# Separate completion semaphores for the two halves of the broadcast `rho` row loads in a four-layer graph attention kernel

A Trainium2 kernel in raw Bass, reviewed for correctness before it was run.

## The reference

~~~python
import numpy as np
import jax
import jax.numpy as jnp
def _softmax(x, axis=-1):
    return jax.nn.softmax(x, axis=axis)
def _gelu(x):
    return jax.nn.gelu(x, approximate=True)
def _silu(x):
    return jax.nn.silu(x)
def _sigmoid(x):
    return jax.nn.sigmoid(x)
def _layernorm(x, axis=-1, eps=1e-05):
    m = jnp.mean(x, axis=axis, keepdims=True)
    v = jnp.var(x, axis=axis, keepdims=True)
    return (x - m) / jnp.sqrt(v + eps)
def _scatter_add(tgt, idx, src, axis=0):
    return tgt.at[idx].add(src)
def _segment_sum(src, seg, n):
    return jax.ops.segment_sum(src, seg, n)
kernel_name = 'mk_adj_preln_d4_adj_r2_61ffff'
def setup_inputs(seed: int=0):
    np.random.seed(seed)
    _w = jnp.asarray
    def _rec_inputs():
        import jax
        import jax.numpy as jnp
        _gk = jax.random.key(seed)
        x = -0.000929 + 1 * jax.random.normal(jax.random.fold_in(_gk, 1), (2048, 128), jnp.float32)
        _a = jax.random.bernoulli(jax.random.fold_in(_gk, 2), 0.0078125, (2048, 2048))
        adj = _a.astype(jnp.int32)
        return (x, adj)
    x, adj = _rec_inputs()
    def _L0_gnn_setup():
        import jax, jax.numpy as jnp
        import numpy as np
        N, F_IN, NHID, NHEADS, OUTDIM = (2048, 128, 128, 8, 128)
        ALPHA = 0.2
        NEG = -9000000000000000.0
        def _gat(x, adj, W_heads, a1, a2, W_out, b_out):
            Wh = jnp.einsum('nf,hfd->hnd', x, W_heads)
            s1 = jnp.einsum('hnd,hd->hn', Wh, a1)
            s2 = jnp.einsum('hnd,hd->hn', Wh, a2)
            e = s1[:, :, None] + s2[:, None, :]
            e = jnp.where(e > 0, e, ALPHA * e)
            e = jnp.where(adj[None, :, :] > 0, e, NEG)
            att = jax.nn.softmax(e, axis=-1)
            hp = jnp.einsum('hnm,hmd->hnd', att, Wh)
            hp = jax.nn.elu(hp)
            feat = jnp.transpose(hp, (1, 0, 2)).reshape(N, NHEADS * NHID)
            return feat @ W_out + b_out
        key = jax.random.key(seed)
        ks = jax.random.split(key, 7)
        x = jax.random.normal(ks[0], (N, F_IN), jnp.float32)
        adj = jax.random.randint(ks[1], (N, N), 0, 2, jnp.int32)
        W_heads = jax.random.normal(ks[2], (NHEADS, F_IN, NHID), jnp.float32) * (1.414 / np.sqrt(F_IN))
        a1 = jax.random.normal(ks[3], (NHEADS, NHID), jnp.float32) * 0.1
        a2 = jax.random.normal(ks[4], (NHEADS, NHID), jnp.float32) * 0.1
        W_out = jax.random.normal(ks[5], (NHID * NHEADS, OUTDIM), jnp.float32) * (1.0 / np.sqrt(NHID * NHEADS))
        b_out = jnp.zeros((OUTDIM,), jnp.float32)
        return {'x': x, 'adj': adj, 'W_heads': W_heads, 'a1': a1, 'a2': a2, 'W_out': W_out, 'b_out': b_out}
    _L0_gnn_all = _L0_gnn_setup()
    _L0_gnn_in = {k: v for k, v in _L0_gnn_all.items() if k in ('W_heads', 'a1', 'a2', 'W_out', 'b_out')}
    del _L0_gnn_all
    def _L1_gnn_setup():
        import jax, jax.numpy as jnp
        import numpy as np
        N_NODES = 4096
        IN_F = 128
        OUT_F = 128
        ALPHA = 0.2
        key = jax.random.key(seed)
        k1, k2, k3, k4 = jax.random.split(key, 4)
        X = jax.random.normal(k1, (N_NODES, IN_F), dtype=jnp.float32)
        A = jax.random.randint(k2, (N_NODES, N_NODES), 0, 2, dtype=jnp.int32)
        W = jax.random.normal(k3, (OUT_F, IN_F), dtype=jnp.float32) * (1.0 / np.sqrt(IN_F))
        r = jax.random.normal(k4, (2 * OUT_F, 1), dtype=jnp.float32)
        return {'X': X, 'A': A, 'W': W, 'r': r}
    _L1_gnn_all = _L1_gnn_setup()
    _L1_gnn_in = {k: v for k, v in _L1_gnn_all.items() if k in ('W', 'r')}
    del _L1_gnn_all
    def _L2_gnn_setup():
        import jax, jax.numpy as jnp
        import numpy as np
        N = 4096
        IN_F = 128
        OUT_F = 128
        ALPHA = 0.2
        NEG_INF = -1000000000000.0
        def _xavier(key, shape, gain=1.414):
            fan_in, fan_out = (shape[0], shape[1])
            bound = gain * np.sqrt(6.0 / (fan_in + fan_out))
            return jax.random.uniform(key, shape, jnp.float32, -bound, bound)
        key = jax.random.key(seed)
        k1, k2, k3, k4 = jax.random.split(key, 4)
        inp = jax.random.normal(k1, (N, IN_F), jnp.float32)
        adj = jax.random.randint(k2, (N, N), 0, 2, jnp.int32)
        W = _xavier(k3, (IN_F, OUT_F))
        a = _xavier(k4, (2 * OUT_F, 1))
        return {'inp': inp, 'adj': adj, 'W': W, 'a': a}
    _L2_gnn_all = _L2_gnn_setup()
    _L2_gnn_in = {k: v for k, v in _L2_gnn_all.items() if k in ('W', 'a')}
    del _L2_gnn_all
    def _L3_gnn_setup():
        import jax, jax.numpy as jnp
        import numpy as np
        ALPHA = 0.2
        NEG_INF = -9000000000000000.0
        key = jax.random.key(seed)
        k1, k2, k3, k4 = jax.random.split(key, 4)
        N, F_in, F_out = (4096, 128, 128)
        x = jax.random.normal(k1, (N, F_in), dtype=jnp.float32)
        adj = jax.random.randint(k2, (N, N), 0, 2, dtype=jnp.int32)
        W = jax.random.normal(k3, (F_in, F_out), dtype=jnp.float32) * (1.0 / np.sqrt(F_in))
        a = jax.random.normal(k4, (2 * F_out, 1), dtype=jnp.float32) * 0.05
        return {'x': x, 'adj': adj, 'W': W, 'a': a}
    _L3_gnn_all = _L3_gnn_setup()
    _L3_gnn_in = {k: v for k, v in _L3_gnn_all.items() if k in ('W', 'a')}
    del _L3_gnn_all
    return {'x': x, 'adj': adj, 'L0_gnn_W_heads': _L0_gnn_in['W_heads'], 'L0_gnn_a1': _L0_gnn_in['a1'], 'L0_gnn_a2': _L0_gnn_in['a2'], 'L0_gnn_W_out': _L0_gnn_in['W_out'], 'L0_gnn_b_out': _L0_gnn_in['b_out'], 'L1_gnn_W': _L1_gnn_in['W'], 'L1_gnn_r': _L1_gnn_in['r'], 'L2_gnn_W': _L2_gnn_in['W'], 'L2_gnn_a': _L2_gnn_in['a'], 'L3_gnn_W': _L3_gnn_in['W'], 'L3_gnn_a': _L3_gnn_in['a']}
def reference(x, adj, L0_gnn_W_heads, L0_gnn_a1, L0_gnn_a2, L0_gnn_W_out, L0_gnn_b_out, L1_gnn_W, L1_gnn_r, L2_gnn_W, L2_gnn_a, L3_gnn_W, L3_gnn_a):
    import jax
    import jax.numpy as jnp
    def _L0_gnn_ref(x, adj, W_heads, a1, a2, W_out, b_out):
        import jax, jax.numpy as jnp
        import numpy as np
        N, F_IN, NHID, NHEADS, OUTDIM = (2048, 128, 128, 8, 128)
        ALPHA = 0.2
        NEG = -9000000000000000.0
        def _gat(x, adj, W_heads, a1, a2, W_out, b_out):
            Wh = jnp.einsum('nf,hfd->hnd', x, W_heads)
            s1 = jnp.einsum('hnd,hd->hn', Wh, a1)
            s2 = jnp.einsum('hnd,hd->hn', Wh, a2)
            e = s1[:, :, None] + s2[:, None, :]
            e = jnp.where(e > 0, e, ALPHA * e)
            e = jnp.where(adj[None, :, :] > 0, e, NEG)
            att = jax.nn.softmax(e, axis=-1)
            hp = jnp.einsum('hnm,hmd->hnd', att, Wh)
            hp = jax.nn.elu(hp)
            feat = jnp.transpose(hp, (1, 0, 2)).reshape(N, NHEADS * NHID)
            return feat @ W_out + b_out
        return _gat(x, adj, W_heads, a1, a2, W_out, b_out)
    def _L1_gnn_ref(X, A, W, r):
        import jax, jax.numpy as jnp
        import numpy as np
        N_NODES = 4096
        IN_F = 128
        OUT_F = 128
        ALPHA = 0.2
        Wh = X @ W.T
        F_out = Wh.shape[-1]
        r_src = r[:F_out, 0]
        r_dst = r[F_out:, 0]
        s_i = Wh @ r_src
        s_j = Wh @ r_dst
        e = s_i[:, None] + s_j[None, :]
        e = jnp.where(e >= 0, e, ALPHA * e)
        e = jnp.where(A == 0, -jnp.inf, e)
        attention = jax.nn.softmax(e, axis=1)
        output = attention @ Wh
        return jax.nn.gelu(output, approximate=False)
    def _L2_gnn_ref(inp, adj, W, a):
        import jax, jax.numpy as jnp
        import numpy as np
        N = 4096
        IN_F = 128
        OUT_F = 128
        ALPHA = 0.2
        NEG_INF = -1000000000000.0
        def _xavier(key, shape, gain=1.414):
            fan_in, fan_out = (shape[0], shape[1])
            bound = gain * np.sqrt(6.0 / (fan_in + fan_out))
            return jax.random.uniform(key, shape, jnp.float32, -bound, bound)
        h = inp @ W
        a1 = a[:OUT_F, 0]
        a2 = a[OUT_F:, 0]
        s1 = h @ a1
        s2 = h @ a2
        e = jax.nn.leaky_relu(s1[:, None] + s2[None, :], negative_slope=ALPHA)
        att = jnp.where(adj > 0, e, NEG_INF)
        att = jax.nn.softmax(att, axis=1)
        h_prime = att @ h
        return jax.nn.elu(h_prime)
    def _L3_gnn_ref(x, adj, W, a):
        import jax, jax.numpy as jnp
        import numpy as np
        ALPHA = 0.2
        NEG_INF = -9000000000000000.0
        h = x @ W
        F_out = h.shape[1]
        a1 = a[:F_out, 0]
        a2 = a[F_out:, 0]
        s1 = h @ a1
        s2 = h @ a2
        e = jax.nn.leaky_relu(s1[:, None] + s2[None, :], negative_slope=ALPHA)
        scores = jnp.where(adj > 0, e, NEG_INF)
        attention = jax.nn.softmax(scores, axis=1)
        h_prime = attention @ h
        return jax.nn.elu(h_prime)
    h = jnp.maximum(_layernorm(x, axis=-1), 0.0)
    x = x + _L0_gnn_ref(h, adj, L0_gnn_W_heads, L0_gnn_a1, L0_gnn_a2, L0_gnn_W_out, L0_gnn_b_out)
    h = jnp.maximum(_layernorm(x, axis=-1), 0.0)
    x = x + _L1_gnn_ref(h, adj, L1_gnn_W, L1_gnn_r)
    h = jnp.maximum(_layernorm(x, axis=-1), 0.0)
    x = x + _L2_gnn_ref(h, adj, L2_gnn_W, L2_gnn_a)
    h = jnp.maximum(_layernorm(x, axis=-1), 0.0)
    x = x + _L3_gnn_ref(h, adj, L3_gnn_W, L3_gnn_a)
    return x
_drawn_inputs = setup_inputs
def setup_inputs(seed=0):
    import zlib
    import numpy as np
    out = dict(_drawn_inputs(seed))
    spreads = {'L0_gnn_b_out': (0.0, 0.1)}
    factors = {'L3_gnn_a': 3.9}
    for name, (base, spread) in spreads.items():
        noise = np.random.default_rng([zlib.crc32(name.encode()), seed]).standard_normal(out[name].shape)
        drawn = base * np.exp(spread * noise) if base else spread * noise
        out[name] = jnp.asarray(drawn.astype(out[name].dtype))
    for name, factor in factors.items():
        out[name] = (out[name] * factor).astype(out[name].dtype)
    return out
~~~

## The kernel before

This version failed with a semaphore race:

~~~text
SemaphoreRace: DVE (I-2539) waits for semaphore $127 rho_in >= 16, which can be met by Pool (I-199) (incremented it to 16) and also by Pool (I-200) (incremented it to 32): on hardware the wait may pass after either.
~~~

~~~python
import concourse.bass as bass
from concourse import mybir
from contextlib import ExitStack
def gat_stack(nc, x, adj_t, w0, a1, a2, w_out, b_out, w1_t, r1, w2, av2, w3, av3, out):
    fp32, bf16, i32 = mybir.dt.float32, mybir.dt.bfloat16, mybir.dt.int32
    ALU, ACT, AX = mybir.AluOpType, mybir.ActivationFunctionType, mybir.AxisListType
    N, D = x.shape
    H = w0.shape[0]
    P = 128
    NT = N // P
    CH = N // 2
    NK = CH // P
    VW = D + 1
    RING = 4
    PER_BANK = 512 // VW
    NB = -(-NK // PER_BANK)
    STAGE = 4
    ALPHA, EPS = 0.2, 1e-5
    U1, U2 = 2 * H, 2 * H + 2
    ctx = ExitStack()
    with ctx:
        def sb(name, shape, dt=fp32):
            return ctx.enter_context(nc.sbuf_tensor(name, shape, dt))
        def sem(name):
            return ctx.enter_context(nc.semaphore(name))
        adjT = sb("adjT", [P, NT, N], bf16)
        stage = sb("stage", [P, STAGE, CH], i32)
        probs = sb("probs", [P, RING, CH])
        rho = sb("rho", [P, N])
        rho_rows = sb("rho_rows", [H, N])
        V = sb("V", [P, NT, VW])
        X = sb("X", [P, NT, D])
        hT = sb("hT", [P, N])
        rows = sb("rows", [P, 2, NK, D])
        hpT = sb("hpT", [P, NK, P])
        W0 = sb("W0", [P, H, D])
        Wout = sb("Wout", [P, H, D])
        WL = sb("WL", [P, 3, D])
        a_rep = sb("a_rep", [P, 2, H * D])
        al_rep = sb("al_rep", [P, 3, 2, D])
        wa0 = sb("wa0", [P, 2, H])
        waL = sb("waL", [P, 3, 2])
        wa_now = sb("wa_now", [P, 2])
        bias_rep = sb("bias_rep", [P, D])
        mean_w = sb("mean_w", [P, H * D])
        ident = sb("ident", [P, P])
        stats = sb("stats", [P, NK, 6])
        mv = sb("mv", [P, NK, 2])
        nwt = sb("nwt", [P, 4, NK])
        seed = sb("seed", [P, NK], i32)
        hsum = sb("hsum", [P, 4])
        hmean = sb("hmean", [P, 2])
        cmax = sb("cmax", [P, H])
        c_row = sb("c_row", [H, 1])
        c_rep = sb("c_rep", [P, H])
        d_all = sb("d_all", [P, H, NT])
        t_all = sb("t_all", [P, H, NT])
        v_all = sb("v_all", [P, H, NT])
        t_now = sb("t_now", [P, NT])
        v_now = sb("v_now", [P, NT])
        den = sb("den", [P, 4, NK])
        rho_dram = nc.dram_tensor("rho_dram", (H, N), fp32, kind="Internal").ap()
        acc = ctx.enter_context(nc.psum_tensor("acc", [P, 2, NB, 512], fp32))
        side = ctx.enter_context(nc.psum_tensor("side", [P, 2, 512], fp32))
        score_bank = acc[:, 1, 2, :]
        s1_banks = [acc[:, 1, 0, :], acc[:, 1, 1, :], side[:, 0, :], side[:, 1, :]]
        x_in = sem("x_in")
        w_in = sem("w_in")
        adj_in = [sem(f"adj_in{s}") for s in range(STAGE)]
        ident_zero = sem("ident_zero")
        ident_ready = sem("ident_ready")
        adj_ready = sem("adj_ready")
        wa_ready = sem("wa_ready")
        dve_step = sem("dve_step")
        act_step = sem("act_step")
        norm_ready = sem("norm_ready")
        h_ready = sem("h_ready")
        hT_psum = sem("hT_psum")
        hT_ready = sem("hT_ready")
        s2_psum = sem("s2_psum")
        cmax_ready = sem("cmax_ready")
        cmaxT_psum = sem("cmaxT_psum")
        c_row_ready = sem("c_row_ready")
        c_psum = sem("c_psum")
        d_ready = sem("d_ready")
        tv_ready = sem("tv_ready")
        s1_psum = sem("s1_psum")
        r_ready = sem("r_ready")
        rho_ready = sem("rho_ready")
        rho_stored = sem("rho_stored")
        rho_in = sem("rho_in")
        hmean_ready = sem("hmean_ready")
        meanw_psum = sem("meanw_psum")
        meanw_ready = sem("meanw_ready")
        wh_psum = sem("wh_psum")
        v_ready = sem("v_ready")
        probs_ready = sem("probs_ready")
        summed = sem("summed")
        rden_ready = sem("rden_ready")
        rows_copied = sem("rows_copied")
        rows_fixed = sem("rows_fixed")
        act_ready = sem("act_ready")
        elu_ready = sem("elu_ready")
        hpT_psum = sem("hpT_psum")
        hpT_ready = sem("hpT_ready")
        proj_psum = sem("proj_psum")
        x_added = sem("x_added")
        out_done = sem("out_done")
        block = ctx.enter_context(nc.Block())
        x_v = x.rearrange("(t p) d -> p t d", p=P)
        out_v = out.rearrange("(t p) d -> p t d", p=P)
        def group(c, k):
            return acc[:, c, k // PER_BANK, (k % PER_BANK) * VW:(k % PER_BANK) * VW + VW]
        @block.sync
        def _(sp):
            for c in range(2):
                sp.dma_start(X[:, c * NK:(c + 1) * NK, :], x_v[:, c * NK:(c + 1) * NK, :]).then_inc(x_in, 16)
            sp.dma_start(W0[:, :, :], w0.rearrange("h f d -> f h d")).then_inc(w_in, 16)
            sp.dma_start(Wout[:, :, :], w_out.rearrange("(h d) o -> d h o", h=H)).then_inc(w_in, 16)
            for l, w in enumerate((w1_t, w2, w3)):
                sp.dma_start(WL[:, l, :], w).then_inc(w_in, 16)
            for s, a in enumerate((a1, a2)):
                sp.dma_start(a_rep[:, s, :], a.rearrange("(o h) d -> o (h d)", o=1).to_broadcast([P, H * D])).then_inc(w_in, 16)
            for l, a in enumerate((r1, av2, av3)):
                sp.dma_start(al_rep[:, l, :, :].rearrange("p s d -> p (s d)"),
                             a.rearrange("k o -> o k").to_broadcast([P, 2 * D])).then_inc(w_in, 16)
            sp.dma_start(bias_rep[:, :], b_out.rearrange("(o d) -> o d", o=1).to_broadcast([P, D])).then_inc(w_in, 16)
            for n in range(2 * NT):
                c, j = n // NT, n % NT
                if n >= STAGE:
                    sp.wait_ge(adj_ready, n - STAGE + 1)
                sp.dma_start(stage[:, n % STAGE, :], adj_t[j * P:(j + 1) * P, c * CH:(c + 1) * CH]).then_inc(adj_in[n % STAGE], 16)
        @block.gpsimd
        def _(pool):
            nc.gpsimd.memset(ident[:, :], 0.0).then_inc(ident_zero, 1)
            pool.wait_ge(ident_zero, 1)
            nc.gpsimd.affine_select(out=ident[:, :], in_=ident[:, :], compare_op=ALU.not_equal, fill=1.0,
                                    base=0, pattern=[[-1, P]], channel_multiplier=1).then_inc(ident_ready, 1)
            for n in range(2 * NT):
                c, j = n // NT, n % NT
                pool.wait_ge(adj_in[n % STAGE], 16 * (n // STAGE + 1))
                nc.gpsimd.tensor_scalar(adjT[:, j, c * CH:(c + 1) * CH], stage[:, n % STAGE, :], 1.0, 0.0,
                                        ALU.min, ALU.max).then_inc(adj_ready, 1)
            pool.wait_ge(rho_ready, 4)
            pool.dma_start(rho_dram[:, :], rho_rows[:, :]).then_inc(rho_stored, 16)
            pool.wait_ge(rho_stored, 16)
            def load_rho(h, c):
                pool.dma_start(rho[:, c * CH:(c + 1) * CH],
                               rho_dram[bass.ds(h, 1), c * CH:(c + 1) * CH].to_broadcast([P, CH])).then_inc(rho_in, 16)
            load_rho(0, 0)
            load_rho(0, 1)
            with pool.Fori(0, H - 1) as h:
                for c in range(2):
                    pool.wait_ge(probs_ready, h * (2 * NT) + (c + 1) * NT)
                    load_rho(h + 1, c)
        @block.tensor
        def _(pe):
            def prologue(n, heads, wa_s1, wa_s2, w_cols, mean):
                if heads > 1:
                    pe.wait_ge(ident_ready, 1)
                for r in range(4):
                    c = r // 2
                    pe.wait_ge(h_ready, n * 2 + c + 1)
                    if r >= 2:
                        pe.wait_ge(hT_ready, n * 4 + r - 1)
                    for k in range(4):
                        last = nc.tensor.transpose(side[:, r % 2, k * P:(k + 1) * P],
                                                   rows[:, c, (r % 2) * 4 + k, :], ident[:, :])
                    last.then_inc(hT_psum, 1)
                pe.wait_ge(hT_ready, n * 4 + 4)
                pe.wait_ge(wa_ready, n + 1)
                for j in range(NT):
                    last = nc.tensor.matmul(score_bank[:, j * heads:(j + 1) * heads], hT[:, j * P:(j + 1) * P],
                                            wa_s2, start=True, stop=True)
                last.then_inc(s2_psum, 1)
                for k in range(4):
                    last = nc.tensor.matmul(s1_banks[k][0:wa_s1.shape[1], :], wa_s1, hT[:, k * 512:(k + 1) * 512],
                                            start=True, stop=True)
                    last.then_inc(s1_psum, 1)
                pe.wait_ge(cmax_ready, n + 1)
                nc.tensor.transpose(score_bank[0:heads, 256:256 + P], cmax[:, 0:heads], ident[:, :]).then_inc(cmaxT_psum, 1)
                pe.wait_ge(c_row_ready, n + 1)
                nc.tensor.matmul(score_bank[:, 384:384 + heads], c_row[0:heads, 0:1].to_broadcast([heads, P]),
                                 ident[0:heads, 0:heads], start=True, stop=True).then_inc(c_psum, 1)
                if mean:
                    pe.wait_ge(hmean_ready, n + 1)
                    pe.wait_ge(r_ready, n * 4 + 4)
                    for k in range(-(-heads * D // 512)):
                        cols = min(512, heads * D)
                        last = nc.tensor.matmul(s1_banks[k][:, 0:cols], hmean[:, 1:2].to_broadcast([P, P]),
                                                w_cols[:, k * cols:(k + 1) * cols], start=True, stop=True)
                    last.then_inc(meanw_psum, 1)
            def project(q, w, before):
                for g in range(4):
                    if g < 2:
                        before()
                    else:
                        pe.wait_ge(v_ready, q * 4 + g - 1)
                    for k in range(4):
                        j = 4 * g + k
                        last = nc.tensor.matmul(side[:, g % 2, k * D:(k + 1) * D], hT[:, j * P:(j + 1) * P], w,
                                                start=True, stop=True)
                    last.then_inc(wh_psum, 1)
            def unit(u, c, q, aside=None):
                for j in range(NT):
                    if j == 0 and not (isinstance(u, int) and u < 2):
                        pe.wait_ge(rows_copied, u - 1)
                    if c == 0 and j % 4 == 0:
                        pe.wait_ge(v_ready, q * 4 + j // 4 + 1)
                    pe.wait_ge(probs_ready, u * NT + j + 1)
                    for k in range(NK):
                        last = nc.tensor.matmul(group(c, k), probs[:, j % RING, k * P:(k + 1) * P], V[:, j, :],
                                                start=(j == 0 and k % PER_BANK == 0), stop=(j == NT - 1),
                                                skip_group_check=True)
                    last.then_inc(summed, 1)
                    if aside is not None and j == 8:
                        pe.wait_ge(v_ready, q * 4 + 4)
                        transpose_rows(u - 1)
                    if aside is not None and j == 11:
                        out_projection(u - 1, aside)
            def transpose_rows(u):
                pe.wait_ge(elu_ready, u + 1)
                if not (isinstance(u, int) and u == 0):
                    pe.wait_ge(x_added, 2 * u)
                for b in range(2):
                    for k in range(4):
                        last = nc.tensor.transpose(side[:, b, k * P:(k + 1) * P], rows[:, 0, 4 * b + k, :], ident[:, :])
                    last.then_inc(hpT_psum, 1)
            def out_projection(u, w):
                for b in range(2):
                    pe.wait_ge(hpT_ready, 2 * u + b + 1)
                    for k in range(4):
                        last = nc.tensor.matmul(side[:, b, k * D:(k + 1) * D], hpT[:, 4 * b + k, :], w,
                                                start=True, stop=True)
                    last.then_inc(proj_psum, 1)
            pe.wait_ge(w_in, 11 * 16)
            prologue(0, H, wa0[:, 0, :], wa0[:, 1, :], W0[:, :, :].rearrange("p h d -> p (h d)"), True)
            project(0, W0[:, 0, :], lambda: pe.wait_ge(meanw_ready, 1))
            unit(0, 0, 0)
            with pe.Fori(0, H - 1) as h:
                unit(2 * h + 1, 1, h, aside=Wout[:, bass.ds(h, 1), :].rearrange("p a d -> p (a d)"))
                project(h + 1, W0[:, bass.ds(h + 1, 1), :].rearrange("p a d -> p (a d)"),
                        lambda: pe.wait_ge(x_added, 4 * h + 2))
                unit(2 * h + 2, 0, h + 1, aside=Wout[:, bass.ds(h, 1), :].rearrange("p a d -> p (a d)"))
            unit(2 * H - 1, 1, H - 1, aside=Wout[:, H - 1, :])
            transpose_rows(2 * H - 1)
            out_projection(2 * H - 1, Wout[:, H - 1, :])
            wa_rep = wa_now[:, 0:1].to_broadcast([P, P])
            prologue(1, 1, wa_rep, wa_now[:, 1:2], None, False)
            project(H, WL[:, 0, :], lambda: pe.wait_ge(r_ready, 8))
            unit(U1, 0, H)
            unit(U1 + 1, 1, H)
            with pe.Fori(0, 2) as l:
                w = WL[:, bass.ds(l + 1, 1), :].rearrange("p a d -> p (a d)")
                prologue(l + 2, 1, wa_rep, wa_now[:, 1:2], w, True)
                project(l + (H + 1), w, lambda: pe.wait_ge(r_ready, l * 4 + 12))
                unit(2 * l + U2, 0, l + (H + 1))
                unit(2 * l + (U2 + 1), 1, l + (H + 1))
        @block.scalar
        def _(act):
            def prologue(n, heads, mean, mean_n):
                for c in range(2):
                    act.wait_ge(norm_ready, n * 2 + c + 1)
                    for k in range(NK):
                        last = nc.scalar.activation(rows[:, c, k, :], X[:, c * NK + k, :], ACT.Relu,
                                                    bias=nwt[:, 3, k:k + 1], scale=nwt[:, 0, k:k + 1])
                    last.then_inc(h_ready, 1)
                    for r in range(2 * c, 2 * c + 2):
                        act.wait_ge(hT_psum, n * 4 + r + 1)
                        nc.scalar.activation(hT[:, r * 512:(r + 1) * 512], side[:, r % 2, :], ACT.Copy,
                                             accum_out=hsum[:, r:r + 1]).then_inc(hT_ready, 1)
                act.wait_ge(d_ready, n + 1)
                t_out = t_all[:, :, :] if heads > 1 else t_now[:, :]
                v_out = v_all[:, :, :] if heads > 1 else v_now[:, :]
                d_in = d_all[:, :, :] if heads > 1 else d_all[:, 0, :]
                nc.scalar.activation(t_out, d_in, ACT.Exp, scale=1 - ALPHA).then_inc(tv_ready, 1)
                nc.scalar.activation(v_out, d_in, ACT.Exp, scale=ALPHA).then_inc(tv_ready, 1)
                r_buf = rho_rows if heads > 1 else rho
                for k in range(4):
                    act.wait_ge(r_ready, n * 4 + k + 1)
                    nc.scalar.activation(r_buf[:, k * 512:(k + 1) * 512], r_buf[:, k * 512:(k + 1) * 512], ACT.Exp,
                                         scale=-(1 - ALPHA)).then_inc(rho_ready, 1)
                if mean:
                    act.wait_ge(meanw_psum, mean_n)
                    for k in range(-(-heads * D // 512)):
                        cols = min(512, heads * D)
                        last = nc.scalar.activation(mean_w[:, k * cols:(k + 1) * cols], s1_banks[k][:, 0:cols], ACT.Copy)
                    last.then_inc(meanw_ready, 1)
            def scale_v(q):
                for g in range(4):
                    act.wait_ge(wh_psum, q * 4 + g + 1)
                    if g == 0:
                        nc.scalar.activation(V[:, :, D], v_now[:, :], ACT.Copy)
                    for k in range(4):
                        last = nc.scalar.activation(V[:, 4 * g + k, 0:D], side[:, g % 2, k * D:(k + 1) * D], ACT.Copy,
                                                    scale=v_now[:, 4 * g + k:4 * g + k + 1])
                    last.then_inc(v_ready, 1)
            def copy_rows(u, c):
                act.wait_ge(rden_ready, u + 1)
                for k in range(NK):
                    last = nc.scalar.activation(rows[:, 0, k, :], group(c, k)[:, 0:D], ACT.Copy, scale=den[:, 3, k:k + 1])
                last.then_inc(rows_copied, 1)
            def elu_parts(u, done):
                act.wait_ge(rows_fixed, done)
                nc.scalar.activation(rows[:, 1, :, :], rows[:, 0, :, :], ACT.Exp).then_inc(act_step, 1)
                act.wait_ge(act_step, done)
                nc.scalar.activation(rows[:, 1, :, :], rows[:, 1, :, :], ACT.Relu, bias=1.0, scale=-1.0).then_inc(act_ready, 1)
            def copy_transposed(u):
                for b in range(2):
                    act.wait_ge(hpT_psum, 2 * u + b + 1)
                    nc.scalar.activation(hpT[:, 4 * b:4 * b + 4, :], side[:, b, :].rearrange("p (k i) -> p k i", k=4),
                                         ACT.Copy).then_inc(hpT_ready, 1)
            def finish(u, c):
                copy_rows(u, c)
                elu_parts(u, u + 1)
                copy_transposed(u)
            prologue(0, H, True, 1)
            act.wait_ge(tv_ready, 2)
            nc.scalar.activation(v_now[:, :], v_all[:, 0, :], ACT.Copy).then_inc(tv_ready, 1)
            act.wait_ge(tv_ready, 3)
            scale_v(0)
            with act.Fori(0, H - 1) as h:
                finish(2 * h, 0)
                nc.scalar.activation(v_now[:, :], v_all[:, bass.ds(h + 1, 1), :].rearrange("p a t -> p (a t)"),
                                     ACT.Copy).then_inc(tv_ready, 1)
                act.wait_ge(tv_ready, h + 4)
                scale_v(h + 1)
                finish(2 * h + 1, 1)
            finish(2 * H - 2, 0)
            finish(2 * H - 1, 1)
            prologue(1, 1, False, None)
            act.wait_ge(tv_ready, H + 4)
            scale_v(H)
            for c in range(2):
                copy_rows(U1 + c, c)
                act.wait_ge(rows_copied, U1 + c + 1)
                nc.scalar.activation(rows[:, 1, :, :], rows[:, 0, :, :], ACT.Gelu).then_inc(act_ready, 1)
            with act.Fori(0, 2) as l:
                prologue(l + 2, 1, True, l + 2)
                act.wait_ge(tv_ready, 2 * l + (H + 6))
                scale_v(l + (H + 1))
                for c in range(2):
                    copy_rows(2 * l + (U2 + c), c)
                    elu_parts(2 * l + (U2 + c), 2 * l + (U1 + c + 1))
        @block.vector
        def _(dve):
            steps = [0]
            class Link:
                base = 0
            def link(ins):
                steps[0] += 1
                ins.then_inc(dve_step, 1)
                dve.wait_ge(dve_step, Link.base + steps[0])
            def norm(n):
                for c in range(2):
                    if c == 1:
                        dve.wait_ge(h_ready, n * 2 + 1)
                    for k in range(NK):
                        last = nc.vector.bn_stats(stats[:, k, :], X[:, c * NK + k, :])
                    link(last)
                    nc.vector.memset(nwt[:, 2, :], 0.0)
                    for k in range(NK):
                        last = nc.vector.bn_aggr(mv[:, k, :], stats[:, k, :])
                    link(last)
                    y, v, s, m = nwt[:, 0, :], nwt[:, 1, :], nwt[:, 2, :], nwt[:, 3, :]
                    link(nc.vector.tensor_scalar(v, mv[:, :, 1], EPS, None, ALU.add))
                    link(nc.vector.tensor_scalar(seed[:, :], v.bitcast(i32), -0.5, 1597463007.0, ALU.mult, ALU.add))
                    g = seed[:, :].bitcast(fp32)
                    for it in range(4):
                        link(nc.vector.scalar_tensor_tensor(s, g, -0.5, g, ALU.mult, ALU.mult))
                        link(nc.vector.tensor_tensor(s, s, v, ALU.mult))
                        link(nc.vector.scalar_tensor_tensor(y, s, 1.5, g, ALU.add, ALU.mult))
                        g = y
                    nc.vector.scalar_tensor_tensor(m, mv[:, :, 0], -1.0, y, ALU.mult, ALU.mult).then_inc(norm_ready, 1)
            def prologue(n, heads, mean):
                norm(n)
                dve.wait_ge(s2_psum, n + 1)
                s2 = score_bank[:, 0:NT * heads].rearrange("p (t h) -> p h t", h=heads)
                nc.vector.tensor_reduce(cmax[:, 0:heads], s2, AX.X, ALU.max).then_inc(cmax_ready, 1)
                if mean:
                    dve.wait_ge(hT_ready, n * 4 + 4)
                    link(nc.vector.tensor_reduce(hmean[:, 0:1], hsum[:, :], AX.X, ALU.add))
                    nc.vector.tensor_scalar(hmean[:, 1:2], hmean[:, 0:1], 1.0 / N, None, ALU.mult).then_inc(hmean_ready, 1)
                else:
                    nc.vector.memset(hmean[:, :], 0.0).then_inc(hmean_ready, 1)
                dve.wait_ge(cmaxT_psum, n + 1)
                nc.vector.tensor_reduce(c_row[0:heads, :], score_bank[0:heads, 256:256 + P], AX.X, ALU.max).then_inc(c_row_ready, 1)
                dve.wait_ge(c_psum, n + 1)
                link(nc.vector.tensor_copy(c_rep[:, 0:heads], score_bank[:, 384:384 + heads]))
                if heads > 1:
                    for k in range(heads):
                        last = nc.vector.tensor_scalar(d_all[:, k, :], s2[:, k, :], c_rep[:, k:k + 1], None, ALU.subtract)
                else:
                    last = nc.vector.tensor_scalar(d_all[:, 0, :], score_bank[:, 0:NT], c_rep[:, 0:1], None, ALU.subtract)
                last.then_inc(d_ready, 1)
                r_buf, c_s = (rho_rows, c_row) if heads > 1 else (rho, c_rep)
                for k in range(4):
                    dve.wait_ge(s1_psum, n * 4 + k + 1)
                    m = heads if heads > 1 else P
                    nc.vector.tensor_scalar(r_buf[0:m, k * 512:(k + 1) * 512], s1_banks[k][0:m, :], c_s[0:m, 0:1], 0.0,
                                            ALU.add, ALU.max).then_inc(r_ready, 1)
            def unit(u, c, before, asides=()):
                for j in range(NT):
                    before(j)
                    if not (isinstance(u, int) and u * NT + j < RING):
                        dve.wait_ge(summed, u * NT + j - RING + 1)
                    nc.vector.scalar_tensor_tensor(probs[:, j % RING, :], rho[:, c * CH:(c + 1) * CH], t_now[:, j:j + 1],
                                                   adjT[:, j, c * CH:(c + 1) * CH], ALU.max, ALU.mult).then_inc(probs_ready, 1)
                    for at, work in asides:
                        if at == j:
                            work()
            def denominators(u, c, empties):
                dve.wait_ge(summed, (u + 1) * NT)
                full = NK // PER_BANK
                nc.vector.tensor_copy(den[:, 0, 0:full * PER_BANK].rearrange("p (b g) -> p b g", g=PER_BANK),
                                      acc[:, c, 0:full, D:D + PER_BANK * VW - D:VW])
                link(nc.vector.tensor_copy(den[:, 0, full * PER_BANK:NK],
                                           acc[:, c, full, D:D + (NK - full * PER_BANK - 1) * VW + 1:VW]))
                if empties:
                    nc.vector.tensor_scalar(den[:, 1, :], den[:, 0, :], 0.0, None, ALU.is_equal)
                    link(nc.vector.scalar_tensor_tensor(den[:, 2, :], den[:, 0, :], 0.0, den[:, 0, :], ALU.is_equal, ALU.add))
                    nc.vector.reciprocal(den[:, 3, :], den[:, 2, :]).then_inc(rden_ready, 1)
                else:
                    nc.vector.reciprocal(den[:, 3, :], den[:, 0, :]).then_inc(rden_ready, 1)
            def fill_empty(u, w):
                dve.wait_ge(rows_copied, u + 1)
                for k in range(NK):
                    last = nc.vector.scalar_tensor_tensor(rows[:, 0, k, :], w, den[:, 1, k:k + 1], rows[:, 0, k, :],
                                                          ALU.mult, ALU.add)
                last.then_inc(rows_fixed, 1)
            def elu(u, done):
                dve.wait_ge(act_ready, done)
                ins = nc.vector.scalar_tensor_tensor(rows[:, 0, :, :], rows[:, 0, :, :], 0.0, rows[:, 1, :, :],
                                                     ALU.max, ALU.subtract)
                return ins
            def add_projection(u, c):
                for b in range(2):
                    dve.wait_ge(proj_psum, 2 * u + b + 1)
                    at = X[:, c * NK + 4 * b:c * NK + 4 * b + 4, :]
                    nc.vector.tensor_tensor(at, at, side[:, b, :].rearrange("p (k d) -> p k d", k=4), ALU.add).then_inc(x_added, 1)
            def head0_asides(u, c, w):
                return ((3, lambda: denominators(u, c, True)),
                        (5, lambda: fill_empty(u, w)),
                        (7, lambda: elu(u, u + 1).then_inc(elu_ready, 1)),
                        (15, lambda: add_projection(u, c)))
            dve.wait_ge(w_in, 11 * 16)
            for s in range(2):
                link(nc.vector.tensor_tensor(probs[:, s, :], W0[:, :, :].rearrange("p h d -> p (h d)"), a_rep[:, s, :], ALU.mult))
                nc.vector.tensor_reduce(wa0[:, s, :], probs[:, s, :].rearrange("p (h d) -> p h d", h=H), AX.X, ALU.add)
                link(nc.vector.tensor_tensor(al_rep[:, :, s, :], al_rep[:, :, s, :], WL[:, :, :], ALU.mult))
            link(nc.vector.tensor_reduce(waL[:, :, :], al_rep[:, :, :, :], AX.X, ALU.add))
            nc.vector.memset(wa_now[:, :], 0.0).then_inc(wa_ready, 1)
            dve.wait_ge(x_in, 32)
            prologue(0, H, True)
            dve.wait_ge(h_ready, 2)
            link(nc.vector.tensor_tensor(X[:, :, :], X[:, :, :], bias_rep[:, :].rearrange("p (a d) -> p a d", a=1).to_broadcast([P, NT, D]), ALU.add))
            dve.wait_ge(tv_ready, 1)
            link(nc.vector.tensor_copy(t_now[:, :], t_all[:, 0, :]))
            dve.wait_ge(meanw_ready, 1)
            def first_waits(u):
                def before(j):
                    if j == 0:
                        dve.wait_ge(rho_in, (u + 1) * 16)
                    if isinstance(u, int) and u == 0:
                        dve.wait_ge(adj_ready, j + 1)
                return before
            unit(0, 0, first_waits(0))
            outside = steps[0]
            steps[0] = 0
            with dve.Fori(0, H - 1) as h:
                PER = 1 + 2 * 2
                Link.base = h * PER + outside
                w = mean_w[:, bass.ds(h * D, D)]
                def rho_and_adj(j):
                    if j == 0:
                        dve.wait_ge(rho_in, (2 * h + 2) * 16)
                    dve.wait_ge(adj_ready, NT + j + 1)
                unit(2 * h + 1, 1, rho_and_adj, head0_asides(2 * h, 0, w))
                link(nc.vector.tensor_copy(t_now[:, :], t_all[:, bass.ds(h + 1, 1), :].rearrange("p a t -> p (a t)")))
                unit(2 * h + 2, 0, first_waits(2 * h + 2), head0_asides(2 * h + 1, 1, w))
                assert steps[0] == PER
            Link.base = 0
            steps[0] = outside + (H - 1) * PER
            w = mean_w[:, (H - 1) * D:H * D]
            unit(2 * H - 1, 1, first_waits(2 * H - 1), head0_asides(2 * H - 2, 0, w))
            for _, work in head0_asides(2 * H - 1, 1, w):
                work()
            nothing = lambda j: None
            dve.wait_ge(x_added, 4 * H)
            nc.vector.tensor_copy(wa_now[:, :], waL[:, 0, :]).then_inc(wa_ready, 1)
            prologue(1, 1, False)
            dve.wait_ge(tv_ready, H + 3)
            dve.wait_ge(rho_ready, 8)
            def finish_gelu(u, c):
                denominators(u, c, False)
                dve.wait_ge(act_ready, u + 1)
                at = X[:, c * NK:(c + 1) * NK, :]
                link(nc.vector.tensor_tensor(at, at, rows[:, 1, :, :], ALU.add))
            unit(U1, 0, nothing)
            unit(U1 + 1, 1, nothing, ((3, lambda: denominators(U1, 0, False)),
                                      (7, lambda: (dve.wait_ge(act_ready, U1 + 1), link(nc.vector.tensor_tensor(
                                          X[:, 0:NK, :], X[:, 0:NK, :], rows[:, 1, :, :], ALU.add))))))
            finish_gelu(U1 + 1, 1)
            outside = steps[0]
            steps[0] = 0
            with dve.Fori(0, 2) as l:
                PER = 42
                Link.base = l * PER + outside
                dve.wait_ge(summed, (2 * l + U2) * NT)
                nc.vector.tensor_copy(wa_now[:, :], waL[:, bass.ds(l + 1, 1), :].rearrange("p a s -> p (a s)")).then_inc(wa_ready, 1)
                prologue(l + 2, 1, True)
                dve.wait_ge(tv_ready, 2 * l + (H + 5))
                dve.wait_ge(rho_ready, 4 * l + 12)
                w = mean_w[:, 0:D]
                def finish_elu(c):
                    u, done = 2 * l + (U2 + c), 2 * l + (U1 + 1 + c)
                    at = X[:, c * NK:(c + 1) * NK, :]
                    def add():
                        link(elu(u, 2 * l + (U2 + 1 + c)))
                        link(nc.vector.tensor_tensor(at, at, rows[:, 0, :, :], ALU.add))
                        if c == 0:
                            return
                    return ((3, lambda: denominators(u, c, True)), (5, lambda: fill_empty(u, w)), (7, add))
                unit(2 * l + U2, 0, nothing)
                dve.wait_ge(meanw_ready, l + 2)
                unit(2 * l + (U2 + 1), 1, nothing, finish_elu(0))
                for _, work in finish_elu(1):
                    work()
                assert steps[0] == PER
            nc.vector.tensor_copy(hmean[:, 0:1], X[:, NT - 1, 0:1]).then_inc(out_done, 1)
        @block.sync
        def _(sp):
            sp.wait_ge(out_done, 1)
            sp.dma_start(out_v, X[:, :, :]).then_inc(out_done, 16)
            sp.wait_ge(out_done, 17)
_INS = ["x", "adj_t", "L0_gnn_W_heads", "L0_gnn_a1", "L0_gnn_a2", "L0_gnn_W_out", "L0_gnn_b_out", "L1_gnn_W_t",
        "L1_gnn_r", "L2_gnn_W", "L2_gnn_a", "L3_gnn_W", "L3_gnn_a"]
def kernel(**inputs):
    import numpy as _np
    import concourse.bacc as _bacc
    from concourse import mybir as _mybir
    from concourse.bass_utils import run_bass_kernel_spmd as _run
    laid = dict(inputs)
    laid["adj_t"] = _np.asarray(inputs["adj"]).T
    laid["L1_gnn_W_t"] = _np.asarray(inputs["L1_gnn_W"]).T
    nc = _bacc.Bacc("TRN2", target_bir_lowering=False, num_devices=1)
    arrays, args = {}, []
    for name in _INS:
        a = _np.ascontiguousarray(laid[name])
        arrays[f"in_{name}_dram"] = a
        args.append(nc.dram_tensor(f"in_{name}_dram", a.shape, _mybir.dt.from_np(a.dtype), kind="ExternalInput").ap())
    out = nc.dram_tensor("out_0_dram", inputs["x"].shape, _mybir.dt.float32, kind="ExternalOutput").ap()
    gat_stack(nc, *args, out)
    r = _run(nc, [arrays], core_ids=[0])
    return r.results[0]["out_0_dram"]
~~~

## The change

The kernel runs four pre-norm GAT layers. Layer 0 has eight heads, and its per-head row `rho` is broadcast from DRAM into SBUF in two column halves. The change gives each half its own completion semaphore, `rho_in[0]` and `rho_in[1]`. Each Vector wait then counts only the loads of the half it is about to read, with the head index as the count.

~~~diff
--- before.py
+++ after.py
@@ -87,9 +87,9 @@
         s1_psum = sem("s1_psum")
         r_ready = sem("r_ready")
         rho_ready = sem("rho_ready")
         rho_stored = sem("rho_stored")
-        rho_in = sem("rho_in")
+        rho_in = [sem(f"rho_in{c}") for c in range(2)]
         hmean_ready = sem("hmean_ready")
         meanw_psum = sem("meanw_psum")
         meanw_ready = sem("meanw_ready")
         wh_psum = sem("wh_psum")
@@ -145,9 +145,9 @@
             pool.dma_start(rho_dram[:, :], rho_rows[:, :]).then_inc(rho_stored, 16)
             pool.wait_ge(rho_stored, 16)
             def load_rho(h, c):
                 pool.dma_start(rho[:, c * CH:(c + 1) * CH],
-                               rho_dram[bass.ds(h, 1), c * CH:(c + 1) * CH].to_broadcast([P, CH])).then_inc(rho_in, 16)
+                               rho_dram[bass.ds(h, 1), c * CH:(c + 1) * CH].to_broadcast([P, CH])).then_inc(rho_in[c], 16)
             load_rho(0, 0)
             load_rho(0, 1)
             with pool.Fori(0, H - 1) as h:
                 for c in range(2):
@@ -456,34 +456,34 @@
             link(nc.vector.tensor_tensor(X[:, :, :], X[:, :, :], bias_rep[:, :].rearrange("p (a d) -> p a d", a=1).to_broadcast([P, NT, D]), ALU.add))
             dve.wait_ge(tv_ready, 1)
             link(nc.vector.tensor_copy(t_now[:, :], t_all[:, 0, :]))
             dve.wait_ge(meanw_ready, 1)
-            def first_waits(u):
+            def first_waits(u, h, c):
                 def before(j):
                     if j == 0:
-                        dve.wait_ge(rho_in, (u + 1) * 16)
+                        dve.wait_ge(rho_in[c], (h + 1) * 16)
                     if isinstance(u, int) and u == 0:
                         dve.wait_ge(adj_ready, j + 1)
                 return before
-            unit(0, 0, first_waits(0))
+            unit(0, 0, first_waits(0, 0, 0))
             outside = steps[0]
             steps[0] = 0
             with dve.Fori(0, H - 1) as h:
                 PER = 1 + 2 * 2
                 Link.base = h * PER + outside
                 w = mean_w[:, bass.ds(h * D, D)]
                 def rho_and_adj(j):
                     if j == 0:
-                        dve.wait_ge(rho_in, (2 * h + 2) * 16)
+                        dve.wait_ge(rho_in[1], (h + 1) * 16)
                     dve.wait_ge(adj_ready, NT + j + 1)
                 unit(2 * h + 1, 1, rho_and_adj, head0_asides(2 * h, 0, w))
                 link(nc.vector.tensor_copy(t_now[:, :], t_all[:, bass.ds(h + 1, 1), :].rearrange("p a t -> p (a t)")))
-                unit(2 * h + 2, 0, first_waits(2 * h + 2), head0_asides(2 * h + 1, 1, w))
+                unit(2 * h + 2, 0, first_waits(2 * h + 2, h + 1, 0), head0_asides(2 * h + 1, 1, w))
                 assert steps[0] == PER
             Link.base = 0
             steps[0] = outside + (H - 1) * PER
             w = mean_w[:, (H - 1) * D:H * D]
-            unit(2 * H - 1, 1, first_waits(2 * H - 1), head0_asides(2 * H - 2, 0, w))
+            unit(2 * H - 1, 1, first_waits(2 * H - 1, H - 1, 1), head0_asides(2 * H - 2, 0, w))
             for _, work in head0_asides(2 * H - 1, 1, w):
                 work()
             nothing = lambda j: None
             dve.wait_ge(x_added, 4 * H)
~~~

## The check

The check is the build for the chip, then a run in the instruction-level simulator with its race detector on. The run must end, and the outputs must be finite and agree with the reference within bounds. The ways it can end:

A. it passes
B. a data race: two accesses to the same memory (SBUF, PSUM or DRAM) that nothing orders, a PSUM bank conflict among them
C. a semaphore race: a wait that different increments can meet, or an increment or clear that is not ordered with a wait and can change what the wait sees
D. deadlock or hang: instructions wait on each other for ever, whether the build finds the cycle, the simulator stops, or the run times out
E. NaN or inf turns up in an output or on the way
F. wrong values: finite, but they differ from the reference by more than the check allows
G. a read of memory that was never written or still holds another tile's data, or an access out of bounds
H. the build refuses the kernel: no space, an operand or instruction that the hardware rules do not allow, or a check of the builder such as low-precision accumulation
I. the chip stops the program with an error

## The review, before the run

**The changed semaphores.** `load_rho(h, c)` increments `rho_in[c]` by 16, so head `h` brings it to `(h + 1) * 16`.
- Unit 0 waits for 16 on half 0.
- In the loop, unit `2h+1` waits for `(h + 1) * 16` on half 1. Unit `2h+2` passes `h + 1` to `first_waits` and so waits for `(h + 2) * 16` on half 0.
- Unit 15 waits for 128 on half 1. Pool issues 1 + 7 = 8 loads per half, so both semaphores end at 128.

Two loads of one half must never be in flight together. Load `(h+1, c)` follows `pool.wait_ge(probs_ready, h * (2 * NT) + (c + 1) * NT)`. That count means unit `2h+c` is complete, and the unit began with its own wait on `rho_in[c]`. The next increment therefore comes after the previous wait, and the overwrite of `rho` comes after its last read. Pool depends only on units already finished, so there is no cycle.

**DRAM bounce.** `rho_rows` is stored after `rho_ready >= 4`, and `rho_stored` is awaited before any load. Safe.

**`probs` ring.** The Vector engine waits `summed >= u*NT + j - 3`, so a slot is reused only after its matmuls. With PE held in the aside after j=8, `summed` has reached 9, so Vector can reach j=12. PE then needs `elu_ready`, already issued at j=7. At j=15 Vector needs count 12, which is raised before PE's j=11 projection aside. No deadlock.

**`acc` banks.** PE waits `rows_copied >= u - 1` before unit u, which covers unit u-2's copy. That copy follows `rden_ready`, hence the denominator reads. Trip h=0 waits for 0, which is harmless. `acc[:, 1]` doubles as score, s1 and mean banks. Unit 1 is protected by `meanw_ready` and by probabilities issued after the `d_all` reads; unit `2l+19` by `dve.wait_ge(meanw_ready, l + 2)`.

**`side` banks.** Five users alternate: hidden transposes, s1 scores, projections, head transposes and output projections. Each change of user has a wait: `hT_ready`, `r_ready` or `meanw_ready`, `v_ready`, `hpT_ready`, `x_added`. For example, `x_added >= 4h+2` precedes `project(h+1)`, and unit `2h` supplies exactly that count.

**Accumulation bits.** Only the first group in each bank uses `start`, at j=0. The Trainium skill's PSUM page says this clears the whole bank's written bits, so the neighbouring groups overwrite on j=0. Three groups take 387 of 512 columns.

**`rows`, `hpT`, `den`, `V`.** ACT waits both `hpT_psum` counts before overwriting `rows`. `hpT_psum` for unit u follows `out_projection(u-1)` on PE. `den[:, 3]` is rewritten only after `rows_copied`, or after `act_ready` in the GELU layer. `V` is rewritten after `wh_psum`, which follows the last unit that used it.

**Counts across loops.**
- `tv_ready` is 3 before the head loop, 10 after it, then 12, 14 and 16. These match `h + 4`, `H + 4` and `2l + H + 6`.
- `act_ready` is 16, then 18 after GELU, matching `2l + U2 + 1 + c`.
- `rows_fixed` and `act_step` skip the GELU layer, matching `2l + U1 + c + 1`.
- `dve_step` per trip is 5 and 42 (34 + 4 + 4), both asserted.

**Same-engine hazards.** Dependent Vector reads go through `link` or a cross-engine round trip. `t_now` is overwritten after earlier reads on the same in-order engine, which is only write-after-read.

**Numerics.** `max(rho, t) * v` is the leaky-ReLU softmax weight scaled by a per-row constant. In layer 1, exponents near -50 stay well inside fp32. Denominators of zero are replaced, except in the GELU layer. ELU as `max(x,0) - relu(1-exp(x))` is correct.

**End.** `out_done` takes 1 from Vector and then 16 from the store. The Trainium skill's DMA page advises a dedicated semaphore starting at 0, but the waits for 1 and 17 are unambiguous here.

**Least trusted place.** The head loop with its interleaved `asides` on three engines deserves the least trust. The previous run stopped at the first `rho_in` wait, so it has probably never been exercised.

Chances: A 0.79, B 0.05, C 0.04, D 0.04, E 0.01, F 0.04, G 0.01, H 0.01, I 0.01.

Forecast: A

## The result

The version failed with a data race.

~~~text
RaceCondition: Single-core race (core 0)
WRITE(t_now) without proper synchronization with prior op READ(t_now) which is DVE instruction #134, but this WRITE is only synchronized with DVE instructions through #133.
Prior Instruction I-2692 : DVE TensorScalarPtr wait:S[summed]>=R[DVE_tmp_2689] out=[dt.float32@probs_set:[[4096, 128], [1, 1024]]] in=[dt.float32@rho_set+1024:[[2048, 128], [1, 1024]], dt.float32@t_now_set+12:[[16, 128], [1, 1]], dt.bfloat16@adjT_set+25600:[[32768, 128], [1, 1024]]] op0=AluOpType.max reverse0=False op1=AluOpType.mult reverse1=False apply_transpose=False is_tensor_scalar_addr=False is_scalar_tensor_tensor=True is_tensor_tensor_scan=False negate_second_output=False  update:S[probs_ready]++1
Current Instruction I-2718 : DVE TensorCopy out=[dt.float32@t_now_set:[[16, 128], [1, 16]]] in=[dt.float32@t_all_set:R[DVE_tmp_2721][[128, 128], [1, 16]]]  update:S[dve_step]++1
~~~

## The repair

A later version passed the same check. Against the failing version:

~~~diff
--- before.py
+++ after.py
@@ -476,6 +476,7 @@
                         dve.wait_ge(rho_in[1], (h + 1) * 16)
                     dve.wait_ge(adj_ready, NT + j + 1)
                 unit(2 * h + 1, 1, rho_and_adj, head0_asides(2 * h, 0, w))
+                dve.wait_ge(probs_ready, (2 * h + 2) * NT)
                 link(nc.vector.tensor_copy(t_now[:, :], t_all[:, bass.ds(h + 1, 1), :].rearrange("p a t -> p (a t)")))
                 unit(2 * h + 2, 0, first_waits(2 * h + 2, h + 1, 0), head0_asides(2 * h + 1, 1, w))
                 assert steps[0] == PER
~~~

## Why

**The fault.** The unordered pair lies in the head loop of the Vector engine, in lines the change did not touch. `unit(2 * h + 1, 1, rho_and_adj, ...)` reads `t_now[:, j:j + 1]` sixteen times. The next statement overwrites the whole of `t_now`:

`link(nc.vector.tensor_copy(t_now[:, :], t_all[:, bass.ds(h + 1, 1), :]...))`

No wait between the two covers the last reads. The `link` increments and waits after the copy, so it protects the copy's readers and not the readers before it.

**Which read.** The message gives `rho_set+1024`, `t_now_set+12` and `adjT_set+25600`. The `rho` offset is half 1, and 12 * 2048 + 1024 = 25600, so the read is j = 12 of a half-1 unit.

Counting Vector instructions fixes the trip.
- Set-up, the layer-0 prologue, the bias add and the first `t_now` copy make 91, and unit 0 brings this to 107.
- In unit 1, j = 0..3 ends at 111 and `denominators` at 116.
- Then j = 4, 5 ends at 118, `fill_empty` at 126, j = 6, 7 at 128 and `elu` at 129.
- j = 8..11 are #130 to #133, and j = 12 is #134.

This is trip h = 0, unit 1.

**Why the order stops at #133.** The last ring wait of the unit, at j = 15, is `summed >= u * NT + j - RING + 1` = 16 + 15 - 4 + 1 = 28. PE raises `summed` to 28 after its matmuls for j = 11, for which it waited `probs_ready >= 28`. That proves the first 28 probability instructions complete, which is up to j = 11 of unit 1.

The waits on `proj_psum` in `add_projection` prove no more. PE issues `out_projection` at `j == 11`, before it waits for j = 12. So j = 12, 13, 14 and 15 are all uncovered; the tool names the first. The same arithmetic holds for every trip.

**The repair.** Its one line is `dve.wait_ge(probs_ready, (2 * h + 2) * NT)`, placed before the copy. Unit 2h+1 ends with that count: 32 at h = 0, 224 at h = 6. `probs_ready` is incremented only by the instructions that read `t_now`, each on completion, so the wait orders all sixteen reads before the write.

This is a real ordering edge and not a silenced check. It cannot deadlock, since every increment it needs has been issued by Vector before it. The later version with this line passed.

**What the split of `rho_in` did.** It has nothing to do with this race. The previous version stopped on a wait for 16 on `rho_in`, which is the wait of unit 0, before the head loop. With the two semaphores the run got past it, and the passing version keeps them. The change removed the first fault and uncovered one already in the code.

**Not settled.** No run shows whether j = 13 to 15 would each have been reported, nor what values the unordered version would have given.

## On a chip

Nothing shown settles whether the chip would go wrong here. The Trainium skill's page on VectorE perf modes measures stale data for a read after an unsynchronised write on that engine, but it gives no measurement for one instruction's write after an earlier instruction's read. In the code, two `tensor_tensor` adds also stand between the j = 15 read and the copy, which makes real harm look less likely but does not prove the order.

## The review in hindsight

The review found the very access and dismissed it: "`t_now` is overwritten after earlier reads on the same in-order engine, which is only write-after-read." It assumed, without checking, that issue order on one engine orders a write behind earlier reads. The code's own `link`, which makes Vector wait for its own increments, was taken as a rule for dependent reads only.

The number that exposes the race was also in the review. For the `probs` ring it wrote "At j=15 Vector needs count 12", meaning twelve of the unit's sixteen steps. Used for `t_now`, the same count says that four reads remain unproven when the copy issues. No other wait on the Vector engine before the copy reaches past j = 11.

The semaphore counts for `rho_in` were right, and the head loop was rightly named the least trusted place, as probably never exercised. That remark should have led to a check of every buffer overwritten in the loop, single-engine ones included. Case B was given 0.05.

## What to carry to other kernels

In hand-synchronised code under a race detector, treat a write after a read on the same engine as needing a wait, just like a read after a write. For each overwrite of a small per-iteration operand, find the waits before it and count which earlier instructions they prove complete; a ring wait of depth R like this one, taken alone, leaves the last R steps unproven. A wait placed after the write does not help its earlier readers. When a fix lets a run go past an early failure, review the code behind that point as never run.
